# A change to a kernel

A Trainium2 kernel in raw Bass for eight cores. Each change is traced through the code before it is run; then its result is given, and at the end why.

## The inputs

From the reference program:

~~~python
kernel_name = 'mk_recurrent_d2_jaxref_r8_80c78b'
~~~

The reference program's inputs, by name, type and shape, before any split over the cores:

~~~text
L0_attn_x: float32 [1, 1024, 256]
L0_attn_Wq: float32 [256, 256]
L0_attn_bq: float32 [256]
L0_attn_Wk: float32 [256, 256]
L0_attn_bk: float32 [256]
L0_attn_Wv: float32 [256, 256]
L0_attn_bv: float32 [256]
L0_attn_Wo: float32 [256, 256]
L0_attn_bo: float32 [256]
L0_ffn_wq_gate: int32 [704, 256]
L0_ffn_s_gate: float32 [704]
L0_ffn_wq_up: int32 [704, 256]
L0_ffn_s_up: float32 [704]
L0_ffn_wq_down: int32 [256, 704]
L0_ffn_s_down: float32 [256]
L1_attn_Wq: float32 [256, 2048]
L1_attn_Wk: float32 [256, 512]
L1_attn_Wv: float32 [256, 512]
L1_attn_Wo: float32 [2048, 256]
L1_ffn_Wr: float32 [8, 256]
L1_ffn_Wg: float32 [8, 176, 256]
L1_ffn_Wu: float32 [8, 176, 256]
L1_ffn_Wd: float32 [8, 256, 176]
L1_ffn_Wsg: float32 [352, 256]
L1_ffn_Wsu: float32 [352, 256]
L1_ffn_Wsd: float32 [256, 352]
~~~

## The kernel

This version passes the check below. Parts that the changes do not touch are left out, as marked.

~~~python
from contextlib import ExitStack
from itertools import zip_longest
import numpy as np
import concourse.bass as bass
from concourse import mybir
F32, F32R = mybir.dt.float32, mybir.dt.float32r
F16, BF16, I32 = mybir.dt.float16, mybir.dt.bfloat16, mybir.dt.int32
ALU = mybir.AluOpType
ACT = mybir.ActivationFunctionType
AX = mybir.AxisListType
CORES = 8
P = 128
T = 1024
D = 256
NT = T // P
NK = D // P
HALF = 512
NC = T // HALF
EPS = 1e-5
MASKED = -3.0e38
H0, DH0 = 16, 16
SCALE0 = DH0 ** -0.5
# ... lines 23 to 29 left out
TOPK = 2
ZERO_POINT = 128.0
ROWS = T // CORES
ROWS_T = ROWS // NT
QB = 4
class Scope:
    def __init__(self, nc, tag=""):
        self.nc, self.tag, self.stack = nc, tag, ExitStack()
    def __enter__(self):
        self.stack.__enter__()
        return self
    def __exit__(self, *a):
        return self.stack.__exit__(*a)
    def sb(self, name, shape, dt):
        return self.stack.enter_context(self.nc.sbuf_tensor(self.tag + name, shape, dt))
    def ps(self, name, shape, dt=F32):
        return self.stack.enter_context(self.nc.psum_tensor(self.tag + name, shape, dt))
    def sem(self, name):
        return self.stack.enter_context(self.nc.semaphore(self.tag + name))
def f32(ap):
    return ap.bitcast(F32)
def three_pass(pe, out, terms, start=True, stop=True, check=True):
    n, last = 0, None
    for a_hi, a_lo, b_hi, b_lo in terms:
        for a, b in ((a_hi, b_hi), (a_hi, b_lo), (a_lo, b_hi)):
            last = pe.matmul(out, a, b, start=start and n == 0,
                             stop=stop and n == 3 * len(terms) - 1, skip_group_check=not check)
            n += 1
    return last
def project_values(pe, out, t, xn_hi, xn_lo, wv):
    cut = slice(t * P, t * P + P)
    three_pass(pe, out, [(xn_hi[:, k, cut], xn_lo[:, k, cut], wv["wv_hi"][:, k, :], wv["wv_lo"][:, k, :])
                         for k in range(NK)], stop=False)
    pe.matmul(out, wv["ident_r"][:, :], wv["bv_hi"][:, :], start=False, stop=False)
    return pe.matmul(out, wv["ident_r"][:, :], wv["bv_lo"][:, :], start=False, stop=True)
def norm_project0(nc, w, x0, xn_tok, xn_hi, xn_lo, ident, zero, qz, kz, vz, wv, v_raw):
    QK = 2 * H0 * DH0
    PAIR = 2
    PAIRS = NT // PAIR
    PROJ = 4
    LAG = PROJ - 1
    PER_BANK = NT // PROJ
    BY_DVE = 1
    with Scope(nc) as s:
# ... lines 74 to 98 left out
        def pairs(z):
            return z.rearrange("p h r d -> p (h r d)").rearrange("p (a c) -> p a c", c=P)
        def rotated(t, a, n):
            return rot[:, t % 2, a * D:a * D + D].rearrange("p (h d) -> p h d", h=H0)\
                .unsqueeze(2).broadcast_to([P, H0, n, DH0])
        def rows_to(b, t):
            at = slice(4 * (b % 2), 4 * (b % 2) + 4)
            return qz[:, t * P // HALF, at, t * P % HALF:t * P % HALF + P] if b < 2 else kz[:, at, tok(t)]
        def halves(t, a):
            z = (zq, zk)[a][:, t % 2]
            return (z[:, :, 0:2, :], z[:, :, 2:3, :]) if a == 0 else (z[:, :, 0:3:2, :], z[:, :, 1:2, :])
        with nc.Block() as block:
            @block.sync
            def _(sp):
                for sem, group in w["loads"]:
                    for out, src in group:
                        sp.dma_start(out, src).then_inc(sem, 16)
                for sem, group in w["loads"]:
                    sp.wait_ge(sem, 16 * len(group))
            @block.tensor
            def _(pe):
                def norm_transposed(b):
                    for t in range(PAIR * b, PAIR * b + PAIR):
                        pe.wait_ge(norm_done, t + 1)
                        for k in range(NK):
                            at = k * PAIR * P + t % PAIR * P
                            last = pe.transpose(tp[b][:, at:at + P], xn_tok[:, t, k * P:k * P + P], ident[:, :])
                    last.then_inc(xT_ready, 1)
                def project(t):
                    if t == 0:
                        pe.wait_ge(w_lo_done["pool"], 1)
                        pe.wait_ge(w_lo_done["dve"], 1)
                    if t >= PROJ:
                        pe.wait_ge(qk_done, t - PROJ + 1)
                    pe.wait_ge(lo_done, t // PAIR + 1)
                    three_pass(pe, proj[t % PROJ], [(xn_hi[:, k, tok(t)], xn_lo[:, k, tok(t)],
                                                           w["w0_hi"][:, k, :], w["w0_lo"][:, k, :]) for k in range(NK)])\
                        .then_inc(proj_ready, 1)
                def to_rows(t):
# ... lines 138 to 141 left out
                    for b in range(4):
                        if t == 0:
                            pe.wait_ge(lo_done, b + 1)
                        else:
                            pe.wait_ge(tp_dve if b < BY_DVE else tp_act,
                                       (t - 1) * BY_DVE + b + 1 if b < BY_DVE else (t - 1) * (4 - BY_DVE) + b - BY_DVE + 1)
                        z = pairs((zq if b < 2 else zk)[:, t % 2])
                        for j in range(4):
                            last = pe.transpose(tp[b][:, j * P:j * P + P], f32(z[:, 4 * (b % 2) + j, :]), ident[:, :])
                        last.then_inc(tp_ready, 1)
                def values(b):
                    pe.wait_ge(qk_done, NT - PROJ + b + 1)
                    pe.wait_ge(w_lo_done["pool"], 3)
                    for t in range(PER_BANK * b, PER_BANK * (b + 1)):
                        project_values(pe, proj[b][:, t % PER_BANK * D:t % PER_BANK * D + D], t, xn_hi, xn_lo, wv)
# ... lines 157 to 160 left out
                norm_transposed(PAIRS - 1)
                for t in range(1, NT + LAG):
                    if t < NT:
                        project(t)
                    if t >= LAG:
                        to_rows(t - LAG)
                    if NT - 1 <= t < NT - 1 + PROJ:
                        values(t - NT + 1)
            @block.vector
            def _(dve):
                def small(n):
# ... lines 172 to 175 left out
                    elif n == 1:
                        dve.wait_ge(sd_done, 1)
                        step = dve.reciprocal(y, sd)
                    else:
                        dve.wait_ge(small_done, n)
                        if n == 2:
# ... lines 182 to 184 left out
                        elif n == 4:
                            step = dve.tensor_scalar(y2, z, -0.5, 1.5, ALU.mult, ALU.add)
                        else:
                            step = dve.tensor_tensor(rstd, y, y2, ALU.mult)
                    step.then_inc(small_done, 1)
                def normed(t):
                    dve.wait_ge(small_done, 6)
                    dve.tensor_scalar(xn_tok[:, t, :], x0[:, t, :], mv[:, t, 0:1], ln[:, 5, t:t + 1],
                                      ALU.subtract, ALU.mult).then_inc(norm_done, 1)
                def norm_lo(b):
                    cut = slice(b * PAIR * P, (b + 1) * PAIR * P)
                    dve.wait_ge(hi_done, b + 1)
                    dve.tensor_tensor(xn_lo[:, :, cut], tp[b][:, :].rearrange("p (k c) -> p k c", k=NK),
                                      f32(xn_hi[:, :, cut]), ALU.subtract).then_inc(lo_done, 1)
# ... lines 199 to 206 left out
                for b in range(PAIRS):
# ... lines 208 to 213 left out
                    if b >= 1:
                        norm_lo(b - 1)
                for t in range(NT + LAG):
                    if t == 1:
                        norm_lo(PAIRS - 1)
                    if t < NT:
# ... lines 220 to 230 left out
                        def table(tab, lo):
                            v = tab[:, t, :, lo::2] if lo is not None else tab[:, t, :, :]
                            n = DH0 // 2 if lo is not None else DH0
                            return v.unsqueeze(2).broadcast_to([P, 2, H0, n])
                        dve.tensor_tensor(y1, x, table(w["rope_c"], None), ALU.mult).then_inc(terms_done, 1)
                        dve.tensor_tensor(y2[:, :, :, 0::2], x[:, :, :, 1::2], table(w["rope_s"], 0),
                                          ALU.mult).then_inc(terms_done, 1)
                        dve.tensor_tensor(y2[:, :, :, 1::2], x[:, :, :, 0::2], table(w["rope_s"], 1),
                                          ALU.mult).then_inc(terms_done, 1)
                    if t >= LAG:
                        for b in range(BY_DVE):
                            dve.wait_ge(tp_ready, 4 * (t - LAG) + b + 1)
                            dve.tensor_copy(rows_to(b, t - LAG), tp[b][:, :].rearrange("p (a c) -> p a c", a=4)).then_inc(tp_dve, 1)
            @block.gpsimd
            def _(pool):
# ... lines 246 to 307 left out
def attention0(nc, qz, kz, vz, v_raw, ident, diag_ident, diag_mask, diag_mask_t, att):
    PHASES = ((0, 0), (0, 1), (1, 0), (1, 1), (2, 0), (2, 1), (3, 1), (3, 0))
    HG = 4
    QBLOCKS = HALF // P
    MAX_UNITS = (
# ... lines 313 to 315 left out
    MAX_SLOT = ((24, 7, 16), (0, 16, 11, 24, 7, 20, 28))
    SLOTS = 32
    ROW_SLOTS = SLOTS // QBLOCKS
    EXP_UNITS = (
        (((0, 0, 512),), ((1, 128, 384), (3, 384, 128)), ((2, 256, 256),)),
        tuple(((j, 512, 512),) for j in range(5)) + (((5, 640, 384), (7, 896, 128)), ((6, 768, 256),)))
    NP = len(PHASES)
    COUNT = [HG * len(EXP_UNITS[c]) for _, c in PHASES]
    FIRST = [sum(COUNT[:p]) for p in range(NP)]
    ALL = sum(COUNT)
    units = [(p, u, hh) for p, (_, c) in enumerate(PHASES) for u in range(len(EXP_UNITS[c])) for hh in range(HG)]
    quads = [(p, u) for p, (_, c) in enumerate(PHASES) for u in range(len(EXP_UNITS[c]))]
    LAST_QUAD = [(FIRST[p] + COUNT[p]) // HG - 1 for p in range(NP)]
    LAG = 39
    LAG_PV = LAG + 6
    NB, NV, RING = 7, 4, 3
    pv_step = lambda quad: HG * quad + LAG_PV
    M_STEP = [FIRST[p] + COUNT[p] + 3 for p in range(NP)]
    T_STEP = [pv_step(LAST_QUAD[p]) + 3 for p in range(NP)]
    STEPS = T_STEP[-1] + 1
    width = lambda unit: sum(w for _, _, w in unit)
    ring_jobs = []
    for step in range(STEPS):
        ring_jobs += [("S", step)] if step < ALL else []
        ring_jobs += [("E", step - LAG)] if 0 <= step - LAG < ALL else []
        ring_jobs += [("m", p) for p in range(NP) if M_STEP[p] == step]
        ring_jobs += [("T", p) for p in range(NP) if T_STEP[p] == step]
    ring_index = {job: r for r, job in enumerate(ring_jobs)}
    with Scope(nc) as s:
        prob = s.sb("a0_prob", [P, RING, HG, HALF], F32)
        part = s.sb("a0_part", [P, 2, 2, HG, SLOTS], F32)
        neg = s.sb("a0_neg", [P, 2, HG * QBLOCKS], F32)
        neg_parts = s.sb("a0_neg_parts", [P, 2, 2, 2, HG // 2 * QBLOCKS], F32R)
        m_rows = s.sb("a0_m_rows", [2 * HG * QBLOCKS, 2, P], F32)
        o_sb = s.sb("a0_o_sb", [P, 2, HALF], F32)
        rinv = s.sb("a0_rinv", [P, 2, QBLOCKS, HG], F32)
        V = [v_raw[n // 2][:, n % 2 * HALF:n % 2 * HALF + HALF] for n in range(NV)]
        ring = [s.ps(f"a0_ring{b}", [P, HALF]) for b in range(NB - NV)] + V[::-1]
        O = s.ps("a0_O", [P, HALF])
        part_set, v_out = s.sem("a0_part_set"), s.sem("a0_v_out")
        pieces_ready, max_done, neg_done = s.sem("a0_pieces_ready"), s.sem("a0_max_done"), s.sem("a0_neg_done")
        neg_hi_done, neg_lo_done = s.sem("a0_neg_hi_done"), s.sem("a0_neg_lo_done")
        m_ready, m_done = s.sem("a0_m_ready"), s.sem("a0_m_done")
        m_placed = [s.sem(f"a0_m_placed{n}") for n in range(2)]
        scores_ready, exp_done = s.sem("a0_scores_ready"), s.sem("a0_exp_done")
        pv_done, o_done = s.sem("a0_pv_done"), s.sem("a0_o_done")
        t_ready, rinv_done, att_done = s.sem("a0_t_ready"), s.sem("a0_rinv_done"), s.sem("a0_att_done")
        def bank_of(job):
            return ring[ring_index[job] % NB]
        def by_side(hh):
            return hh % 2 * HG // 2 + hh // 2
        def by_slot(x):
            return x.rearrange("p (h b a) -> p h b a", b=2, a=2)
        def in_order(x):
            return x.rearrange("p (h a b) -> p h b a", a=2, b=2)
        def where(p, hh):
            h = HG * PHASES[p][0] + hh
            return h // 2, slice(64 * (h % 2), 64 * (h % 2) + 64)
        with nc.Block() as block:
            @block.sync
            def _(sp):
                for p, (g, c) in enumerate(PHASES):
                    sp.wait_ge(m_done, p + 1)
                    for side in range(2):
                        row = 64 * side + 3 * DH0
                        sp.dma_start(f32(qz[row:row + 2, c, HG // 2 * g:HG // 2 * (g + 1), :]),
                                     m_rows[HG * QBLOCKS * side:HG * QBLOCKS * (side + 1), p % 2, :])\
                            .then_inc(m_placed[p % 2], 16)
                for n in range(2):
                    sp.wait_ge(m_placed[n], 16 * NP)
            @block.tensor
            def _(pe):
                def bank_free(job):
                    r = ring_index[job]
                    if r >= NB:
                        kind, n = ring_jobs[r - NB]
                        pe.wait_ge({"S": max_done, "E": exp_done, "m": m_done, "T": att_done}[kind], n + 1)
                    elif r >= NB - NV:
                        pe.wait_ge(v_out, r - (NB - NV) + 1)
                    return ring[r % NB]
                def pieces(n):
                    p, u, hh = units[n]
                    pair, rows = where(p, hh)
                    bank, at = bank_free(("S", n)), 0
                    for i, k, w in MAX_UNITS[PHASES[p][1]][u]:
                        diag = (i + 1) * P == k + w
                        last = pe.matmul(bank[:, at:at + w], qz[rows, i // QBLOCKS, pair, i % QBLOCKS * P:i % QBLOCKS * P + P], kz[rows, pair, k:k + w],
                                         start=True, stop=not diag)
                        at += w
                        if diag:
                            yield
                            pe.matmul(bank[:, at - P:at], diag_ident[rows, 0, :], diag_mask[rows, 0, :],
                                      start=False, stop=False)
                            yield
                            last = pe.matmul(bank[:, at - P // 2:at], diag_ident[rows, 1, :],
                                             diag_mask[rows, 1, P // 2:P], start=False, stop=True)
                        if at == width(MAX_UNITS[PHASES[p][1]][u]):
                            last.then_inc(pieces_ready, 1)
                        yield
                def scores(n):
                    p, u, hh = units[n]
                    pair, rows = where(p, hh)
                    if n == FIRST[p]:
                        pe.wait_ge(m_placed[p % 2], 16 * 2 * (p // 2 + 1))
                    bank, at = bank_free(("E", n)), 0
                    for j, q, w in EXP_UNITS[PHASES[p][1]][u]:
                        last = pe.matmul(bank[:, at:at + w], kz[rows, pair, j * P:j * P + P],
                                         qz[rows, q // HALF, pair, q % HALF:q % HALF + w],
                                         start=True, stop=q != j * P)
                        if q == j * P:
                            yield
                            pe.matmul(bank[:, at:at + P // 2], diag_ident[rows, 0, :], diag_mask_t[rows, 0, 0:P // 2],
                                      start=False, stop=False)
                            yield
                            last = pe.matmul(bank[:, at:at + P], diag_ident[rows, 1, :], diag_mask_t[rows, 1, :],
                                             start=False, stop=True)
                        at += w
                        if at == width(EXP_UNITS[PHASES[p][1]][u]):
                            last.then_inc(scores_ready, 1)
                        yield
                def weighted(quad):
                    p, u = quads[quad]
                    g, c = PHASES[p]
                    pe.wait_ge(exp_done, HG * quad + HG)
                    if quad == 0:
                        pe.wait_ge(v_out, NV)
                    if u == 0 and p >= 1:
                        pe.wait_ge(o_done, p)
                    at, unit = 0, EXP_UNITS[c][u]
                    for n, (j, q, w) in enumerate(unit):
                        for hh in range(HG):
                            last = pe.matmul(O[32 * hh:32 * hh + 32, q - c * HALF:q - c * HALF + w], vz[:, j, HG * g + hh, :],
                                             prob[:, quad % RING, hh, at:at + w], start=u == 0,
                                             stop=quad == LAST_QUAD[p] and n == len(unit) - 1)
                        at += w
                    last.then_inc(pv_done, 1)
                def maxima_transposed(p):
                    pe.wait_ge(neg_lo_done, 2 * p + 2)
                    bank = bank_free(("m", p))
                    pe.transpose(bank[0:2 * HG * QBLOCKS, 0:P], f32(neg_parts[:, p % 2, :, :, :]).rearrange("p s n r -> p (s n r)"), ident[:, :]).then_inc(m_ready, 1)
                def heads_transposed(p):
                    pe.wait_ge(o_done, p + 1)
                    bank = bank_free(("T", p))
                    for b in range(QBLOCKS):
                        last = pe.transpose(bank[:, b * P:b * P + P], o_sb[:, p % 2, b * P:b * P + P], ident[:, :])
                    last.then_inc(t_ready, 1)
                for step in range(STEPS):
                    for _ in zip_longest(pieces(step) if step < ALL else (), scores(step - LAG) if 0 <= step - LAG < ALL else ()):
                        pass
                    for p in range(NP):
                        if M_STEP[p] == step:
                            maxima_transposed(p)
                    if step >= LAG_PV and (step - LAG_PV) % HG == 0 and (step - LAG_PV) // HG < len(quads):
                        weighted((step - LAG_PV) // HG)
                    for p in range(NP):
                        if T_STEP[p] == step:
                            heads_transposed(p)
            @block.scalar
            def _(act):
                for b in reversed(range(NV)):
                    act.activation(vz[:, 2 * b:2 * b + 2, :, 0:DH0], V[b].rearrange("p (t h d) -> p t h d", t=2, h=H0),
                                   ACT.Copy).then_inc(v_out, 1)
                for step in range(STEPS):
                    n = step - LAG
                    if 0 <= n < ALL:
                        p, u, hh = units[n]
                        w = width(EXP_UNITS[PHASES[p][1]][u])
                        act.wait_ge(scores_ready, n + 1)
                        if n // HG >= RING:
                            act.wait_ge(pv_done, n // HG - RING + 1)
                        act.activation(prob[:, n // HG % RING, hh, 0:w], bank_of(("E", n))[:, 0:w], ACT.Exp).then_inc(exp_done, 1)
                    for p in range(NP):
                        if M_STEP[p] == step:
                            act.wait_ge(m_ready, p + 1)
                            if p >= 2:
                                act.wait_ge(m_placed[p % 2], 16 * 2 * (p // 2))
                            act.activation(m_rows[:, p % 2, :], bank_of(("m", p))[0:2 * HG * QBLOCKS, 0:P], ACT.Copy)\
                               .then_inc(m_done, 1)
                        if pv_step(LAST_QUAD[p]) + 1 == step:
                            act.wait_ge(pv_done, LAST_QUAD[p] + 1)
                            if p >= 2:
                                act.wait_ge(t_ready, p - 1)
                            act.activation(o_sb[:, p % 2, :], O[:, :], ACT.Copy).then_inc(o_done, 1)
            @block.gpsimd
            def _(pool):
                pool.memset(part[:, :, :, :, :], MASKED).then_inc(part_set, 1)
                def negated(p):
                    side = [by_slot(neg[:, p % 2, HG // 2 * QBLOCKS * n:HG // 2 * QBLOCKS * (n + 1)]) for n in range(2)]
                    hi, lo = ([in_order(neg_parts[:, p % 2, n, part, :]) for n in range(2)] for part in range(2))
                    pool.wait_ge(neg_done, p + 1)
                    if p >= 2:
                        pool.wait_ge(m_ready, p - 1)
                    for n in range(2):
                        pool.tensor_copy(hi[n], side[n]).then_inc(neg_hi_done, 1)
                    for n in range(2):
                        pool.wait_ge(neg_hi_done, 2 * p + n + 1)
                        pool.tensor_tensor(lo[n], side[n], f32(hi[n]), ALU.subtract).then_inc(neg_lo_done, 1)
                for p in range(NP):
                    negated(p)
            @block.vector
            def _(dve):
                dve.wait_ge(part_set, 1)
                for step in range(STEPS):
                    if step < ALL:
                        p, u, hh = units[step]
                        g, c = PHASES[p]
                        w, slot = width(MAX_UNITS[c][u]), MAX_SLOT[c][u]
                        dve.wait_ge(pieces_ready, step + 1)
                        dve.tensor_reduce(part[:, c, g % 2, by_side(hh), slot:slot + w // P],
                                          bank_of(("S", step))[:, 0:w].rearrange("p (b x) -> p b x", x=P), AX.X,
                                          ALU.max).then_inc(max_done, 1)
                    for p, (g, c) in enumerate(PHASES):
                        end = FIRST[p] + COUNT[p]
                        if step == end - 1:
                            dve.wait_ge(max_done, end)
                            if p >= 2:
                                dve.wait_ge(neg_lo_done, 2 * (p - 1))
                            dve.tensor_reduce(neg[:, p % 2, :], part[:, c, g % 2, :, :]
                                              .rearrange("p h (r x) -> p (h r) x", x=ROW_SLOTS), AX.X, ALU.max, negate=True)\
                               .then_inc(neg_done, 1)
                        if T_STEP[p] == step:
                            sums = bank_of(("T", p))[:, :].rearrange("p (b h x) -> p b h x", b=QBLOCKS, h=HG)
                            dve.wait_ge(t_ready, p + 1)
                            dve.reciprocal(rinv[:, p % 2, :, :], sums[:, :, :, DH0]).then_inc(rinv_done, 1)
                            dve.wait_ge(rinv_done, p + 1)
                            dve.tensor_tensor(att[:, QBLOCKS * c:QBLOCKS * (c + 1), HG * DH0 * g:HG * DH0 * (g + 1)]
# ... lines 542 to 544 left out
def out0_project1(nc, att, w0, w1, s_down, sc, x0, s_tok, xn_hi, xn_lo, x_tok, xn_tok, ident, small, kT, v, qT, gate):
    UNITS = NC * FT0
    TH = NT // NC
    TB = HALF // D
    RU = 4
    half = lambda c: slice(c * HALF, c * HALF + HALF)
    tok = lambda t: slice(t * P, t * P + P)
    CH = 2 * F1
    CHUNKS = HID1 // CH
    HG = (FB1 + 3) // 4
    KVW = KV1 * DH1
    HH = DH1 // 2
    H_OPS = lambda c: 2 * min(c, CHUNKS - 1) + (c == CHUNKS)
    tp_jobs = [("K", t) for t in range(NT)] + [("H", n) for n in range(HG)] + [("Q", n) for n in range(KV1)]
    tp_index = {j: n for n, j in enumerate(tp_jobs)}
    with Scope(nc) as s:
# ... lines 561 to 580 left out
        bank = [s.ps(f"m_bank{b}", [P, HALF]) for b in range(8)]
        aT = bank[4:8]
        A, B = bank[4:6], bank[6:8]
        acc = bank[0:4]
        N = bank[0:2]
# ... lines 586 to 598 left out
        pick_done, xo_done = [s.sem(f"b1_pick_{n}") for n in ("hi", "lo")], s.sem("b1_xo_done")
        logits_ready, route, exp_done = s.sem("b1_logits_ready"), s.sem("b1_route"), s.sem("b1_exp_done")
        gate1_ready, up1_ready, silu1_done = s.sem("b1_gate_ready"), s.sem("b1_up_ready"), s.sem("b1_silu_done")
        h1_done, pad_done = s.sem("b1_h_done"), s.sem("b1_pad_done")
# ... lines 603 to 606 left out
        def wait_down(engine, n):
            if n % FT0 == FT0 - 1:
                engine.wait_ge(tile_ready, TH * (n // FT0 + 1))
            else:
                engine.wait_ge(down_done, n + 1 - n // FT0)
        with nc.Block() as block:
            @block.sync
            def _(sp):
                w1["load"](sp)
                sp.wait_ge(y_ready, NT // TB)
                w1["load_last"](sp)
            @block.tensor
            def _(pe):
                def attention_transposed(n):
                    c, k = n // NK, n % NK
                    for i in range(TH):
                        last = pe.transpose(aT[n][:, tok(i)], att[:, TH * c + i, k * P:k * P + P], ident[:, :])
                    last.then_inc(aT_ready, 1)
                def attention_out(b):
                    pe.wait_ge(a_lo_done, NK * (b * TB // TH + 1))
                    for t in range(TB * b, TB * b + TB):
                        last = three_pass(pe, acc_tile(t), [(a_hi[:, k, tok(t)], a_lo[:, k, tok(t)], wo_hi[:, k, :],
                                                             wo_lo[:, k, :]) for k in range(NK)])
                    last.then_inc(y_ready, 1)
# ... lines 631 to 657 left out
                def norm_transposed(t):
                    pe.wait_ge(norm_done, t + 1)
                    if t >= 2:
                        pe.wait_ge(lo_done, t - 1)
                    for k in range(NK):
                        last = pe.transpose(N[t % 2][:, k * P:k * P + P], xn_tok[:, t, k * P:k * P + P], ident[:, :])
                    last.then_inc(xT_ready, 1)
                def key_value(t):
                    if t == 0:
                        pe.wait_ge(w1["kv_split"], w1["kv_split_at"])
                        pe.wait_ge(h_done, UNITS)
                    if t >= 2:
                        pe.wait_ge(terms_done, 3 * (t - 1))
                        pe.wait_ge(v_done, t - 1)
                    pe.wait_ge(lo_done, t + 1)
                    for to, at, ready in ((A[t % 2], 0, k_ready), (B[t % 2], KVW, v_ready)):
                        three_pass(pe, to[:, 0:KVW], [(xn_hi[:, k, tok(t)], xn_lo[:, k, tok(t)],
                                                       w1["wkv_hi"][:, k, at:at + KVW], w1["wkv_lo"][:, k, at:at + KVW])
                                                      for k in range(NK)]).then_inc(ready, 1)
                def to_tp(kind, n):
                    m = tp_index[kind, n]
                    if m >= 2:
                        pe.wait_ge(tp_done, m - 1)
                    else:
                        pe.wait_ge(u_done, NT)
                    if kind == "H":
# ... lines 684 to 687 left out
                        for b in blocks:
                            last = pe.transpose(tp[m % 2][:, (b % 4) * P:(b % 4) * P + P], hh1[:, b * P:b * P + P],
                                                ident[:, :])
                    else:
                        r = n if kind == "K" else NT + n
                        pe.wait_ge(rot_done, r + 1)
                        for h in range(KV1):
# ... lines 695 to 697 left out
                def logits():
                    pe.wait_ge(xo_done, 1)
                    for k in range(NK):
                        last = pe.matmul(N[0][:, 0:E1], xoT[:, k, :], small["wr"][:, k, :], start=k == 0, stop=k == NK - 1)
                    last.then_inc(logits_ready, 1)
                def gate_up1(c):
                    if c >= 2:
                        pe.wait_ge(h1_done, H_OPS(c - 1))
                    else:
                        pe.wait_ge(terms_done, 3 * (NT - 1 + c))
                        pe.wait_ge(v_done, NT - 1 + c)
                    for to, wx, ready in ((A[c % 2], w1["wg"], gate1_ready), (B[c % 2], w1["wu"], up1_ready)):
                        for k in range(NK):
                            last = pe.matmul(to[:, 0:CH], xoT[:, k, :], wx[:, k, c * CH:c * CH + CH], start=k == 0,
                                             stop=k == NK - 1)
                        last.then_inc(ready, 1)
                def queries(n):
                    pe.wait_ge(h1_done, H_OPS(CHUNKS - 1 if n < 2 else CHUNKS))
                    for k in range(NK):
                        last = pe.matmul(q_bank[n][:, :], xoT[:, k, :], w1["wq"][:, k, n * KVW:n * KVW + KVW],
                                         start=k == 0, stop=k == NK - 1)
                    last.then_inc(q_ready, 1)
                def down1(blocks):
                    pe.wait_ge(tp_done, tp_index["H", HG - 1] + 1)
                    pe.wait_ge(route, 2)
                    for b in blocks:
                        last = pe.matmul(N[0][:, 0:D], hT[:, b, :], w1["wd"][:, b, :], start=b == 0, stop=b == FB1 - 1)
                    if b == FB1 - 1:
                        last.then_inc(down1_ready, 1)
# ... lines 727 to 730 left out
                for n in range(UNITS + 1):
                    if n < UNITS:
                        gate_up0(n)
                    else:
                        norm_transposed(0)
                        norm_transposed(1)
# ... lines 737 to 769 left out
            def _(act):
                def split_hi(t):
                    act.wait_ge(w0["loaded"][t], 16)
                    act.activation(w_hi[:, t, :], raw[:, t, :], ACT.Copy, bias=-ZERO_POINT).then_inc(w_hi_done, 1)
                def hidden0(n):
                    t = n % FT0
                    act.wait_ge(gate_ready, n + 1)
                    if n >= 2:
                        act.wait_ge(h_done, n - 1)
                    act.activation(sg[:, n % 2, :], A[n % 2][:, :], ACT.Silu, scale=sc[:, t, 0:1]).then_inc(silu_done, 1)
                    if n + 2 < FT0:
                        split_hi(n + 2)
                    act.wait_ge(h_done, n + 1)
                    if n >= 2:
                        wait_down(act, n - 2)
                    act.activation(h_hi[:, n % 2, :], hh[:, n % 2, :], ACT.Copy).then_inc(h_hi_done, 1)
                def ffn0_out(t):
                    act.wait_ge(u_done, t + 1)
                    act.activation(u[:, t % RU, :], u[:, t % RU, :], ACT.Silu).then_inc(g_done, 1)
                def deviation(c):
                    cut = slice(TH * c, TH * c + TH)
                    act.wait_ge(small_done, 6 * c + 1)
                    act.activation(ln[:, 1, cut], ln[:, 0, cut], ACT.Sqrt).then_inc(sd_done, 1)
                def norm_hi(t):
                    act.wait_ge(xT_ready, t + 1)
                    act.activation(xn_hi[:, :, tok(t)], N[t % 2][:, 0:D].rearrange("p (k c) -> p k c", k=NK), ACT.Copy)\
                       .then_inc(hi_done, 1)
                def values(t):
                    act.wait_ge(v_ready, t + 1)
                    act.activation(v[:, t, :], B[t % 2][:, 0:KVW], ACT.Copy).then_inc(v_done, 1)
                def from_tp(kind, n):
# ... lines 801 to 805 left out
                    elif kind == "Q":
                        act.activation(qT[:, n, :, :, :].rearrange("p a h i -> p h a i"),
                                       tp[m % 2][:, :].rearrange("p (h a i) -> p h a i", h=GH1, a=QB), ACT.Copy)\
                           .then_inc(tp_done, 1)
                    else:
                        full = min(4, FB1 - 4 * n)
                        act.activation(hT[:, 4 * n:4 * n + full, :], blocks[:, 0:full, :], ACT.Copy).then_inc(tp_done, 1)
                def silu1(c):
                    act.wait_ge(gate1_ready, c + 1)
                    if c >= 2:
                        act.wait_ge(h1_done, H_OPS(c - 1))
                    act.activation(sg1[:, c % 2, :], A[c % 2][:, 0:CH], ACT.Silu).then_inc(silu1_done, 1)
# ... lines 818 to 841 left out
                act.wait_ge(route, 2)
                act.activation(e[:, 1, :], e[:, 0, :], ACT.Exp).then_inc(exp_done, 1)
                silu1(0)
                from_tp("K", NT - 2)
# ... lines 846 to 861 left out
            def _(pool):
                w1["split"](pool)
                def gated(t):
                    pool.wait_ge(g_done, t + 1)
                    if t == 0:
                        pool.wait_ge(y_done, NT // TB)
                    pool.tensor_tensor(u[:, t % RU, :], u[:, t % RU, :], s_tok[:, t, :], ALU.mult).then_inc(prod_done, 1)
                def rotate(r):
                    pool.wait_ge(terms_done, 3 * r + 3)
                    if r >= 2:
                        job = ("K", r - 2) if r - 2 < NT else ("Q", r - 2 - NT)
                        pool.wait_ge(tp_ready, tp_index[job] + 1)
                    pool.tensor_tensor(rot[:, r % 2, :], t1[:, r % 2, :], t2[:, r % 2, :], ALU.add).then_inc(rot_done, 1)
# ... lines 875 to 881 left out
            def _(dve):
                def split_lo(t):
                    dve.wait_ge(w_hi_done, t + 1)
                    dve.scalar_tensor_tensor(w_lo[:, t, :], raw[:, t, :], -ZERO_POINT, f32(w_hi[:, t, :]), ALU.add,
                                             ALU.subtract).then_inc(w_lo_done, 1)
# ... lines 887 to 900 left out
                def scaled(t):
                    dve.wait_ge(tile_ready, t // 2 * 2 + 2)
                    if t >= RU:
                        dve.wait_ge(x_done, t - RU + 1)
                    dve.tensor_tensor(u[:, t % RU, :], acc_tile(t), s_down[:, :], ALU.mult).then_inc(u_done, 1)
                def layer0_out(t):
                    dve.wait_ge(prod_done, t + 1)
                    if t == 0:
                        dve.wait_ge(w1["kv_split"], w1["kv_split_at"])
                    dve.tensor_tensor(x_tok[:, t, :], u[:, t % RU, :], x0[:, t, :], ALU.add).then_inc(x_done, 1)
                def norm_stats(t):
                    dve.wait_ge(x_done, t + 1)
                    dve.bn_stats(stats[:, t, :], x_tok[:, t, :]).then_inc(stats_done, 1)
                def norm_aggr(t):
                    dve.wait_ge(stats_done, t + 1)
                    dve.bn_aggr(mv[:, t, :], stats[:, t, :]).then_inc(aggr_done, 1)
                def norm_small(c, n):
# ... lines 918 to 922 left out
                    elif n == 1:
                        dve.wait_ge(sd_done, c + 1)
                        step = dve.reciprocal(y, sd)
                    else:
                        dve.wait_ge(small_done, 6 * c + n)
                        if n == 2:
# ... lines 929 to 931 left out
                        elif n == 4:
                            step = dve.tensor_scalar(y2, z, -0.5, 1.5, ALU.mult, ALU.add)
                        else:
                            step = dve.tensor_tensor(rstd, y, y2, ALU.mult)
                    step.then_inc(small_done, 1)
                def normed(t):
                    dve.wait_ge(small_done, 6 * (t // TH + 1))
                    dve.tensor_scalar(xn_tok[:, t, :], x_tok[:, t, :], mv[:, t, 0:1], ln[:, 5, t:t + 1],
                                      ALU.subtract, ALU.mult).then_inc(norm_done, 1)
                def norm_lo(t):
                    dve.wait_ge(hi_done, t + 1)
                    dve.tensor_tensor(xn_lo[:, :, tok(t)], N[t % 2][:, 0:D].rearrange("p (k c) -> p k c", k=NK),
                                      f32(xn_hi[:, :, tok(t)]), ALU.subtract).then_inc(lo_done, 1)
                def rope(r, x, table, n):
# ... lines 946 to 955 left out
                    elif n == 1:
                        term = dve.tensor_tensor(swapped[:, :, 0:HH], heads[:, :, HH:DH1], wide(sin[:, 0:HH], KV1), ALU.mult)
                    else:
                        term = dve.tensor_tensor(swapped[:, :, HH:DH1], heads[:, :, 0:HH], wide(sin[:, HH:DH1], KV1),
                                                 ALU.mult)
                    term.then_inc(terms_done, 1)
                def rope_k(t, terms=(0, 1, 2)):
                    dve.wait_ge(k_ready, t + 1)
                    for n in terms:
                        rope(t, A[t % 2], w1["rope_k"][:, t, :], n)
                def pick(c, steps):
                    own = slice(c * P // NC, (c + 1) * P // NC)
                    for n in steps:
                        for part, src in enumerate((xn_hi, xn_lo)):
                            cols = f32(src[:, :, :]).rearrange("p k (r c) -> p k r c", c=CORES)[:, :, own, n]
                            if n == 0:
                                dve.wait_ge(lo_done, TH * (c + 1))
                                step = dve.tensor_scalar(xo[part][:, :, own], cols, small["pick"][:, 0:1], None, ALU.mult)
                            else:
                                dve.wait_ge(pick_done[part], CORES * c + n)
                                step = dve.scalar_tensor_tensor(xo[part][:, :, own], cols, small["pick"][:, n:n + 1],
# ... lines 977 to 1039 left out
                def chain(instruction):
                    step[0] += 1
                    instruction.then_inc(route, 1)
                    dve.wait_ge(route, step[0])
# ... lines 1044 to 1046 left out
                chain(dve.tensor_scalar(e[:, 0, :], lt, sm[:, 0:1], None, ALU.subtract))
                dve.wait_ge(exp_done, 1)
                chain(dve.tensor_reduce(sm[:, 0:1], e[:, 1, :], AX.X, ALU.add))
                chain(dve.reciprocal(sm[:, 1:2], sm[:, 0:1]))
# ... lines 1051 to 1056 left out
                chain(dve.tensor_tensor(cmp[:, 2, :], cmp[:, 1, :], small["earlier"][:, :], ALU.mult))
# ... lines 1058 to 1076 left out
def attention1(nc, x_tok, sel, kT, v, qT, gate, ident, ident_bf, mask, wo_dram, out):
    UNITS = KV1 * QB
    KEYS = T // QB
# ... lines 1080 to 1085 left out
    PER = first_chunk[QB] // 2
    RP = 4
    PV_STEP = 2 * QB - 1
    O_STEP, Y_STEP = PV_STEP + QB, PV_STEP + QB + 1
    with Scope(nc) as s:
# ... lines 1091 to 1100 left out
        S = [s.ps(f"a1_S{b}", [P, 2 * HALF]) for b in range(2)]
        X = [s.ps(f"a1_X{b}", [P, HALF]) for b in range(2)]
        O = s.ps("a1_O", [P, HALF])
        Y = s.ps("a1_Y", [P, HALF])
        own_ready, own_done = s.sem("a1_own_ready"), s.sem("a1_own_done")
        wo_loaded, stored = s.sem("a1_wo_loaded"), s.sem("a1_stored")
        scores_ready, max_done, exp_done = s.sem("a1_scores_ready"), s.sem("a1_max_done"), s.sem("a1_exp_done")
# ... lines 1108 to 1110 left out
        def chunk_copies(u, odd):
            for m in range(first_chunk[u], first_chunk[u + 1]):
                if m % 2 == odd:
                    j = 4 * (m - first_chunk[u])
                    n = min(4, blocks(u) - j)
                    yield m, pT[u // QB % 2][:, j:j + n, u % QB, :], X[m % 2][:, 0:n * P].rearrange("p (a c) -> p a c", c=P)
        with nc.Block() as block:
            @block.sync
            def _(sp):
                sp.dma_start(wo[:, :, :], wo_dram).then_inc(wo_loaded, 16)
                sp.wait_ge(end, 2)
                sp.dma_start(out, res[:, :]).then_inc(stored, 16)
                sp.wait_ge(stored, 16)
            @block.tensor
            def _(pe):
                def scores(u):
                    g, a, n = u // QB, u % QB, length(u)
                    if u >= 2:
                        pe.wait_ge(exp_done, u - 1)
                    for at in range(0, n, HALF):
                        to = min(at + HALF, n)
                        pe.matmul(S[u % 2][:, at:to], qT[:, g, a, :, :].rearrange("p h i -> p (h i)"),
                                  kT[:, g, at:to], start=True, stop=to != n)
                    pe.matmul(S[u % 2][:, n - KEYS:n], ident_bf[:, :], mask[:, :], start=False, stop=True)\
                        .then_inc(scores_ready, 1)
                def own_rows(t):
                    pe.matmul(Y[:, 0:D], sel[:, t, :], x_tok[:, t, :], start=t == 0, stop=t == NT - 1)\
                        .then_inc(own_ready, 1)
                def prob_transposed(u, part):
                    pe.wait_ge(norm_done, u + 1)
                    for m in range(first_chunk[u], first_chunk[u + 1])[part:part + 1]:
                        if m >= 2:
                            pe.wait_ge((x_act_done, x_dve_done)[m % 2], m // 2)
                        j = 4 * (m - first_chunk[u])
                        for b in range(j, min(j + 4, blocks(u))):
                            last = pe.transpose(X[m % 2][:, (b - j) * P:(b - j) * P + P],
                                                prob[:, u % RP, b * P:b * P + P], ident[:, :])
                        last.then_inc(x_ready, 1)
                def attend(g, part):
                    pe.wait_ge(x_act_done, PER * (g + 1))
                    pe.wait_ge(x_dve_done, PER * (g + 1))
                    if g:
                        pe.wait_ge(o_done, g)
                    for j in range(NT // QB * part, NT // QB * (part + 1)):
                        a = j // 2
                        last = pe.matmul(O[:, a * P:QB * P], v[:, j, g * DH1:g * DH1 + DH1],
                                         pT[g % 2][:, j, a:QB, :].rearrange("p a c -> p (a c)"),
                                         start=j == 0, stop=j == NT - 1)
                    if part == QB - 1:
                        last.then_inc(o_ready, 1)
                def project_out(h):
                    if h == 0:
                        pe.wait_ge(wo_loaded, 16)
                        pe.wait_ge(own_done, 1)
                    pe.wait_ge(o_done, h // GH1 + 1)
                    last = pe.matmul(Y[:, 0:D], oT[:, h, :], wo[:, h, :], start=h == 0, stop=h == KV1 * GH1 - 1)
                    if h == KV1 * GH1 - 1:
                        last.then_inc(y_ready, 1)
# ... lines 1169 to 1182 left out
            def _(act):
                for step in range(Y_STEP + KV1 * GH1):
                    if 1 <= step < UNITS + 1:
                        u = step - 1
                        n = length(u)
                        act.wait_ge(max_done, u + 1)
                        if u >= RP:
                            act.wait_ge(x_ready, first_chunk[u - RP + 1])
                        act.activation(prob[:, u % RP, 0:n], S[u % 2][:, 0:n], ACT.Exp, bias=neg_max[:, u:u + 1],
                                       accum_out=sums[:, u:u + 1]).then_inc(exp_done, 1)
                    if 4 <= step < UNITS + 4:
                        u = step - 4
# ... lines 1195 to 1209 left out
            def _(dve):
                for step in range(UNITS + 3):
                    if step < UNITS:
                        u = step
                        dve.wait_ge(scores_ready, u + 1)
                        dve.tensor_reduce(neg_max[:, u:u + 1], S[u % 2][:, 0:length(u)], AX.X, ALU.max, negate=True)\
                           .then_inc(max_done, 1)
                    if 1 <= step < UNITS + 1:
                        u = step - 1
                        dve.wait_ge(exp_done, u + 1)
                        dve.reciprocal(rinv[:, u:u + 1], sums[:, u:u + 1]).then_inc(rinv_done, 1)
                        dve.wait_ge(rinv_done, u + 1)
# ... lines 1222 to 1311 left out
            def load_f0(sp):
                for t in range(FT0):
                    sp.dma_start(raw_f0[:, t, :], a["wf0"][:, t, :]).then_inc(f0_loaded[t], 16)
                sp.dma_start(raw_kv, a["wkv1"]).then_inc(kv_loaded, 16)
# ... lines 1316 to 1324 left out
                def load_weight(sp, name):
                    full = wts[name]
                    sp.dma_start(full[(slice(None),) * len(full.shape)], a[name]).then_inc(wts_loaded, 16)
                def load_layer1(sp):
                    load_f0(sp)
                    for name in names:
                        if name != "wq":
                            load_weight(sp, name)
                def load_queries1(sp):
                    load_weight(sp, "wq")
                    sp.wait_ge(wts_loaded, 16 * len(names))
                def split_kv(pool):
                    pool.wait_ge(kv_loaded, 16)
                    for k in range(NK):
                        pool.tensor_tensor(wkv_hi[:, k, :], raw_kv[:, k, :],
                                           zero[:, :].broadcast_to([P, 2 * KV1 * DH1]), ALU.add).then_inc(kv_split, 1)
                        pool.wait_ge(kv_split, 2 * k + 1)
                        pool.tensor_tensor(wkv_lo[:, k, :], raw_kv[:, k, :], f32(wkv_hi[:, k, :]), ALU.subtract)\
                            .then_inc(kv_split, 1)
# ... lines 1344 to 1350 left out
def build_program(shapes):
    nc = bass.Bass("TRN2", target_bir_lowering=False)
    a = {n: nc.dram_tensor(f"in_{n}", shape, dt, kind="ExternalInput").ap() for n, (shape, dt) in shapes.items()}
    a["out"] = nc.dram_tensor("out_x", (ROWS, D), F32, kind="ExternalOutput").ap()
    build(nc, a)
    return nc
# ... lines 1357 to 1360 left out
    def tables(half):
        inv = f(1.0) / f(10000.0) ** (np.arange(half, dtype=f) / f(half))
        ang = (pos[:, None] * inv[None, :]).astype(f)
        return np.cos(ang.astype(np.float64)).astype(f), np.sin(ang.astype(np.float64)).astype(f)
# ... lines 1365 to 1368 left out
        both = np.stack([tab * f(SCALE0), tab], 1)
# ... lines 1370 to 1377 left out
    for core in range(CORES):
# ... lines 1379 to 1388 left out
def _rows(w):
    return np.ascontiguousarray(w.reshape(w.shape[0] // P, P, w.shape[1]).transpose(1, 0, 2))
def _ffn0_tiles(wg, wu, wd):
    def pad(w):
        out = np.zeros((FT0 * P, D), w.dtype)
        out[:w.shape[0]] = w
        return out.reshape(FT0, P, D)
    def up(w):
        return pad(w).reshape(FT0, P, NK, P).transpose(0, 3, 2, 1).reshape(FT0, P, NK * P)
    return np.ascontiguousarray(np.concatenate([pad(wd.T), up(wg), up(wu)], 2).transpose(1, 0, 2))
# ... lines 1399 to 1430 left out
~~~

## The check

Each version is built for the chip and then run in the instruction-level simulator with its race detector on. The run must end, and the outputs must be finite and agree with the reference within bounds. A version can fail by a data race, a semaphore race, a deadlock, NaN or inf, wrong values, a read of memory that it has not written, or a refusal by the build. The simulator fills memory that was never written with NaN and refuses most reads of bytes that still belong to an earlier tile.

## Change 1, to the kernel above

~~~diff
--- before.py
+++ after.py
@@ -334,10 +334,16 @@
     T_STEP = [pv_step(LAST_QUAD[p]) + 3 for p in range(NP)]
     STEPS = T_STEP[-1] + 1
     width = lambda unit: sum(w for _, _, w in unit)
+    def units_at(step):
+        n = step - LAG
+        if step < LAG:
+            return [m for m in (step, step + 1) if m < LAG] if step % 2 == 0 else [], []
+        if step < ALL:
+            return [step], [n]
+        return [], [m for m in (n, n + 1) if m < ALL] if n % 2 else []
     ring_jobs = []
     for step in range(STEPS):
-        ring_jobs += [("S", step)] if step < ALL else []
-        ring_jobs += [("E", step - LAG)] if 0 <= step - LAG < ALL else []
+        ring_jobs += [("S", m) for m in units_at(step)[0]] + [("E", m) for m in units_at(step)[1]]
         ring_jobs += [("m", p) for p in range(NP) if M_STEP[p] == step]
         ring_jobs += [("T", p) for p in range(NP) if T_STEP[p] == step]
     ring_index = {job: r for r, job in enumerate(ring_jobs)}
@@ -353,11 +359,13 @@
         ring = [s.ps(f"a0_ring{b}", [P, HALF]) for b in range(NB - NV)] + V[::-1]
         O = s.ps("a0_O", [P, HALF])
         part_set, v_out = s.sem("a0_part_set"), s.sem("a0_v_out")
-        pieces_ready, max_done, neg_done = s.sem("a0_pieces_ready"), s.sem("a0_max_done"), s.sem("a0_neg_done")
+        pieces_ready = [s.sem(f"a0_pieces_ready{n}") for n in range(2)]
+        max_done, neg_done = s.sem("a0_max_done"), s.sem("a0_neg_done")
         neg_hi_done, neg_lo_done = s.sem("a0_neg_hi_done"), s.sem("a0_neg_lo_done")
         m_ready, m_done = s.sem("a0_m_ready"), s.sem("a0_m_done")
         m_placed = [s.sem(f"a0_m_placed{n}") for n in range(2)]
-        scores_ready, exp_done = s.sem("a0_scores_ready"), s.sem("a0_exp_done")
+        scores_ready = [s.sem(f"a0_scores_ready{n}") for n in range(2)]
+        exp_done = s.sem("a0_exp_done")
         pv_done, o_done = s.sem("a0_pv_done"), s.sem("a0_o_done")
         t_ready, rinv_done, att_done = s.sem("a0_t_ready"), s.sem("a0_rinv_done"), s.sem("a0_att_done")
         def bank_of(job):
@@ -410,7 +418,7 @@
                             last = pe.matmul(bank[:, at - P // 2:at], diag_ident[rows, 1, :],
                                              diag_mask[rows, 1, P // 2:P], start=False, stop=True)
                         if at == width(MAX_UNITS[PHASES[p][1]][u]):
-                            last.then_inc(pieces_ready, 1)
+                            last.then_inc(pieces_ready[n % 2], 1)
                         yield
                 def scores(n):
                     p, u, hh = units[n]
@@ -431,7 +439,7 @@
                                              start=False, stop=True)
                         at += w
                         if at == width(EXP_UNITS[PHASES[p][1]][u]):
-                            last.then_inc(scores_ready, 1)
+                            last.then_inc(scores_ready[n % 2], 1)
                         yield
                 def weighted(quad):
                     p, u = quads[quad]
@@ -460,7 +468,8 @@
                         last = pe.transpose(bank[:, b * P:b * P + P], o_sb[:, p % 2, b * P:b * P + P], ident[:, :])
                     last.then_inc(t_ready, 1)
                 for step in range(STEPS):
-                    for _ in zip_longest(pieces(step) if step < ALL else (), scores(step - LAG) if 0 <= step - LAG < ALL else ()):
+                    for_max, for_exp = units_at(step)
+                    for _ in zip_longest(*(pieces(n) for n in for_max), *(scores(n) for n in for_exp)):
                         pass
                     for p in range(NP):
                         if M_STEP[p] == step:
@@ -480,7 +489,7 @@
                     if 0 <= n < ALL:
                         p, u, hh = units[n]
                         w = width(EXP_UNITS[PHASES[p][1]][u])
-                        act.wait_ge(scores_ready, n + 1)
+                        act.wait_ge(scores_ready[n % 2], n // 2 + 1)
                         if n // HG >= RING:
                             act.wait_ge(pv_done, n // HG - RING + 1)
                         act.activation(prob[:, n // HG % RING, hh, 0:w], bank_of(("E", n))[:, 0:w], ACT.Exp).then_inc(exp_done, 1)
@@ -520,7 +529,7 @@
                         p, u, hh = units[step]
                         g, c = PHASES[p]
                         w, slot = width(MAX_UNITS[c][u]), MAX_SLOT[c][u]
-                        dve.wait_ge(pieces_ready, step + 1)
+                        dve.wait_ge(pieces_ready[step % 2], step // 2 + 1)
                         dve.tensor_reduce(part[:, c, g % 2, by_side(hh), slot:slot + w // P],
                                           bank_of(("S", step))[:, 0:w].rearrange("p (b x) -> p b x", x=P), AX.X,
                                           ALU.max).then_inc(max_done, 1)
~~~

### Trace

1. The diff, hunk by hunk.
   - `units_at(step)` is new; it names the S and E units that a step issues. `ring_jobs` is built from it, so ring positions and bank choice (`ring[r % 7]`) depend on it.
   - `pieces_ready` and `scores_ready` become lists of two semaphores each. `max_done`, `neg_done` and `exp_done` stay single.
   - `pieces` and `scores` increment entry `n % 2`.
   - The tensor loop interleaves every generator that `units_at` names.
   - ScalarE waits on `scores_ready[n % 2]` for `n // 2 + 1`. VectorE waits on `pieces_ready[step % 2]` for `step // 2 + 1`.

2. Constants. `EXP_UNITS` has 3 units for c=0 and 7 for c=1, so COUNT is 12 or 28.
   - ALL = 4·12 + 4·28 = 160.
   - FIRST = 0, 12, 40, 52, 80, 92, 120, 148.
   - M_STEP = 15, 43, 55, 83, 95, 123, 151, 163.
   - LAST_QUAD = 2, 9, 12, 19, 22, 29, 36, 39.
   - T_STEP = 56, 84, 96, 124, 136, 164, 192, 204, and STEPS = 205.

3. Is every unit issued exactly once?
   - Head: step 0 gives S0, S1; step 1 nothing; step 36 gives S36, S37; step 38 gives S38 only, because `m < LAG` drops 39.
   - Middle: step 39 gives S39, E0; step 159 gives S159, E120.
   - Tail: step 160 has n=121, odd, so E121, E122; step 161 nothing; step 198 has n=159 and gives E159 only; step 200 has n=161 and the list is empty.
   - The conditional expressions bind before the comma, so both returns are pairs. Coverage is complete with no repeats.

4. Does the ring order match the order in which the tensor queue calls `bank_free`? `zip_longest` starts its generators left to right, so S n takes its bank before S n+1, as in `ring_jobs`. Each step then does m and last T, in both places.
   - m0 at step 15 follows S14, S15 (issued at 14), so r=16, as before the change.
   - T5 at step 164 now follows E125, E126; `ring_jobs` and the queue agree on this.
   - All three engines look banks up through the same `ring_index`. Agreement holds.

5. Can an early unit get a bank still in use, or two live banks coincide? S n and S n+1 in the head have adjacent r, so they differ modulo 7. S7 (r=7) waits for `max_done` 1, S8 does not follow a pair start and waits for 2. S3 to S6 wait for `v_out` 1 to 4, matching the reversed V order. S22 has r=23 and its predecessor is m0 (r=16), so it waits for `m_done` 1. Every reuse waits for the consumer of job r−7.

6. Do paired matmuls collide inside the array? Phases and quads have multiples of 4 units, so hh parity equals n parity, and `where` gives rows 0-63 for even and 64-127 for odd. Pairs (0,1) and (121,122) use opposite row tiles. The Trainium skill (PSUM) says two row tiles must not write one bank at the same time; the pair writes different banks. Inside one bank only one generator runs, so the `start=True` groups and their diagonal additions keep their order. No other group's start touches the bank between them.

7. Do the parity semaphores count correctly? S0 raises [0] to 1 and S1 raises [1] to 1; the VectorE waits are 1 and 1. S39: [1] has had 1,3,…,39, i.e. 20 increments, and the wait is 39//2+1 = 20. E159: 80 odd units, wait 80. In the tail, E123 and E124 belong to different quads: the unit of quad 30 is a single 512-wide piece and so is quad 31's, but quads near 35 and 36 differ in length. There the even unit could finish before the odd one. A single count would then name the wrong unit; the separate semaphores remove that. Within one parity a later unit starts only in a later step, and the Trainium skill's TensorE page states matmuls complete in program order. Closed.

8. Deadlock in the head? S n+1 waits on VectorE finishing S n−6 at the latest, whose pieces are already issued. VectorE in between waits for `neg_lo_done` only when p ≥ 2. `negated(0)` needs `neg_done` 1, after S11. m0 at step 15 needs `neg_lo_done` 2; nothing there depends on S16. ScalarE does its four V copies first and then reaches m0, waiting for `m_ready` 1. No cycle.

9. Deadlock in the tail? E n+1 waits for ring job r−7, at latest about E n−5. That exponential sits at ScalarE step n+34. The O copies before it need weighted products issued at tensor step n+32 or earlier, and the current step is n+39.
   - `pv_done` for E n−5 needs quad (n−5)//4−3, issued by step n+28.
   - T5: the seven jobs before are E122, E123, E124, m7, E125, E126 and, one further, E121, so it waits for `exp_done` 122. Its `o_done` 6 comes from ScalarE step 162, which needs quad 29 at tensor step 161. Already issued.
   - T6 waits for E148: quad 37, needing `pv_done` 35, so quad 34 at step 181, before 192.
   - T7 is preceded by E159…E155, T6, E154; it waits for `exp_done` 155. Fine.
   - An E unit seven after T5 waits for `att_done` 6; VectorE has no S work after step 159 and only needs `t_ready` 6. The final lines of that VectorE block are left out, but they are untouched.

10. Are the maxima in place for the early scores? E148 begins phase 7 and now goes with E147 at step 186. Its generator first waits `m_placed[1]` ≥ 16·2·4 = 128. The m7 copy follows the transpose at step 163, and SyncE's DMAs depend on nothing later. In the head, S units of phase 1 read `qz` chunk 1 while the DMAs for phase 0 write rows 48-49 and 112-113 of chunk 0. For the same phase, the DMA follows `m_done`, hence `max_done` for all its units. No overlap.

11. Other hazards. `prob` slots are still guarded by `pv_done`, and exponentials keep their ScalarE order; `weighted` waits `exp_done` 4q+4 with scores through at least 4q+6 issued. `part` and `neg` are written by VectorE in the old order. Two semaphores are added in a scope of about twenty; totals outside are not fully printed. No SBUF or PSUM grows.

12. Weighing. The riskiest new access is the tail's early second score unit, notably E148 and the units around T5 and T6. It is closed by `bank_free` on the shared `ring_index`, the `m_placed` wait, and the parity semaphores. No fault was found; the forecast is that the version passes.

Verdict before the run: it passes the check (chance of passing: 90 in 100).

### Result

The version passed the check. It also gave the right result on a Trainium2 chip.

## Why change 1 passed

A near version failed with a data race:

~~~text
PsumBankConflict: PSUM bank conflict (core 0): Activation READ(a0_ring2) and the earlier PE WRITE(a0_ring2) both use PSUM bank 6, partitions 0-31, and nothing orders them: the earlier instruction is PE instruction #1291 and engine Activation is only synchronized with PE instructions through #1288.
Prior Instruction I-2211 :  PE Matmult out=[dt.float32@a0_ring2_set+384:[[512, 128], [1, 128]]] in=[dt.bfloat16@diag_mask_t_set+16512:[[256, 64], [1, 128]], dt.bfloat16@diag_ident_set+16512:[[256, 64], [1, 128]]] start_tensor_calc=False stop_tensor_calc=True tile_size=(64, 128) tile_position=(64, 0)  update:S[a0_scores_ready]++1
[cut]
~~~

From that version to this one (the hunks that bear on the fault; 2 others are left out):

~~~diff
--- before.py
+++ after.py
@@ -360,9 +360,11 @@
         O = s.ps("a0_O", [P, HALF])
         part_set, v_out = s.sem("a0_part_set"), s.sem("a0_v_out")
-        pieces_ready, max_done, neg_done = s.sem("a0_pieces_ready"), s.sem("a0_max_done"), s.sem("a0_neg_done")
+        pieces_ready = [s.sem(f"a0_pieces_ready{n}") for n in range(2)]
+        max_done, neg_done = s.sem("a0_max_done"), s.sem("a0_neg_done")
         neg_hi_done, neg_lo_done = s.sem("a0_neg_hi_done"), s.sem("a0_neg_lo_done")
         m_ready, m_done = s.sem("a0_m_ready"), s.sem("a0_m_done")
         m_placed = [s.sem(f"a0_m_placed{n}") for n in range(2)]
-        scores_ready, exp_done = s.sem("a0_scores_ready"), s.sem("a0_exp_done")
+        scores_ready = [s.sem(f"a0_scores_ready{n}") for n in range(2)]
+        exp_done = s.sem("a0_exp_done")
         pv_done, o_done = s.sem("a0_pv_done"), s.sem("a0_o_done")
         t_ready, rinv_done, att_done = s.sem("a0_t_ready"), s.sem("a0_rinv_done"), s.sem("a0_att_done")
@@ -438,5 +440,5 @@
                         at += w
                         if at == width(EXP_UNITS[PHASES[p][1]][u]):
-                            last.then_inc(scores_ready, 1)
+                            last.then_inc(scores_ready[n % 2], 1)
                         yield
                 def weighted(quad):
@@ -488,5 +490,5 @@
                         p, u, hh = units[n]
                         w = width(EXP_UNITS[PHASES[p][1]][u])
-                        act.wait_ge(scores_ready, n + 1)
+                        act.wait_ge(scores_ready[n % 2], n // 2 + 1)
                         if n // HG >= RING:
                             act.wait_ge(pv_done, n // HG - RING + 1)
~~~

The place most open to failure is the tail, where `units_at` issues two score units together. E143 is `((5, 640, 384), (7, 896, 128))` and takes six rounds of the interleaving. E144 is `((6, 768, 256),)` and takes three.

In the near version both increment one `scores_ready`. E144's increment comes first and brings it to 144, the value that ScalarE awaits for E143. By the printed code E143 is ring job 160+143+8+6 = 317, so its bank is `ring[2]`, which is `a0_ring2`. Its last write is columns 384 to 511, from rows 64 up. That is the message's prior instruction. Three E143 matmuls follow E144's last, which fits #1288 against #1291.

The deciding rule comes from the code and the message: a shared count does not say which unit raised it. The passing version uses `last.then_inc(scores_ready[n % 2], 1)` and `act.wait_ge(scores_ready[n % 2], n // 2 + 1)`. Two units of one parity never share a step, and the skill's TensorE page has matmuls complete in program order.

The original kernel was safe with one count because each step issued only one score unit. Head pairs lie in one quad with equal piece lists, so the S unit issued first also ends first.

The trace in hindsight. The forecast was right. Step 7 decided it: the later unit "could finish before the odd one", and parity semaphores remove that. It pointed to quads 35 and 36, whose boundary pair is E143 and E144, but did not count the rounds (six against three). The near version's message confirms the hazard.

Step 11 is false in "with scores through at least 4q+6 issued". For quad 39 that would be 162, while the last unit is E159, which is 4q+3; the wait for 160 is still met.

Step 12 names "notably E148" as riskiest. E147 and E148 take three rounds each and E147 increments first; the exposed pairs are E143/E144 and E155/E156.

Step 10's chunk claim for the S units rests on the omitted `MAX_UNITS`. Step 8's "S n−6 at the latest" overlooks m0, which is ring job 16: S17 is job 18 and waits for job 11, which is S11, or S n−5. S11 was issued at step 10, so the conclusion stands. The pass settles the deadlock and bank doubts of steps 5, 8 and 9.

To carry over. When a change interleaves two units that share a completion semaphore, count the instructions of each pair, especially across a boundary where lengths change, and check that the awaited value can be reached only after the awaited unit's own last instruction.
